# A change to a kernel

A Trainium2 kernel in raw Bass for eight cores. Each change is traced through the code before it is run; then its result is given, and at the end why.

## The inputs

From the reference program:

~~~python
kernel_name = 'mk_flamingo_gated_d2_seqx_r8_7cd373'
~~~

The reference program's inputs, by name, type and shape, before any split over the cores:

~~~text
x: float32 [4, 256, 256]
ctx_512: float32 [4, 256, 64]
g_xattn: float32 [2]
g_ffn: float32 [2]
L0_xattn_q_norm_w: float32 [256]
L0_xattn_k_norm_w: float32 [64]
L0_xattn_w_out: float32 [256, 256]
L0_ffn_w1: float32 [1024, 256]
L0_ffn_b1: float32 [1024]
L0_ffn_w2: float32 [256, 1024]
L0_ffn_b2: float32 [256]
L1_xattn_Wq: float32 [2048, 256]
L1_xattn_w_kc_q: float32 [16, 128, 192]
L1_xattn_w_kc_kv: float32 [16, 128, 64]
L1_xattn_W_qr: float32 [16, 192, 64]
L1_xattn_W_kr: float32 [16, 64, 64]
L1_xattn_Wo: float32 [256, 2048]
L1_ffn_router_w: float32 [64, 256]
L1_ffn_gate_up_proj: float32 [64, 128, 256]
L1_ffn_down_proj: float32 [64, 256, 64]
L1_ffn_shared_gate_w: float32 [64, 256]
L1_ffn_shared_up_w: float32 [64, 256]
L1_ffn_shared_down_w: float32 [256, 64]
L1_ffn_shared_expert_gate_w: float32 [1, 256]
~~~

## The kernel

This version passes the check below. Parts that the changes do not touch are left out, as marked.

~~~python
from contextlib import ExitStack
import numpy as np
import concourse.bass as bass
from concourse import mybir
ALU = mybir.AluOpType
ACT = mybir.ActivationFunctionType
AX = mybir.AxisListType
F32 = mybir.dt.float32
F32R = mybir.dt.float32r
BF16 = mybir.dt.bfloat16
P = 128
CORES = 8
SEQS, T, D = 4, 256, 256
HALVES = T // P
DC = 64
KD = D // P
KT = T // P
EPS = 1e-5
TINY = 1e-5
NEG = -1e30
ROUND = 12582912.0
QH, HD, GROUPS = 16, 16, 4
SETS = QH // GROUPS
STRIP = 2 * HD
HID = 1024
HK = HID // P
HALF = HID // 2
LH, LK, LQ, LR = 16, 128, 192, 64
HP = LH // 2
FCH = 2 * LQ // P
LHALF = LQ // 2
LREST = LHALF - DC
KEYW = 2 * P
# ... lines 34 to 39 left out
GW = KD * 2 * QI
# ... lines 41 to 53 left out
def offsets(table):
    at, out = 0, {}
# ... lines 56 to 61 left out
    own = [np.concatenate([lo[j, :DC], hi[j, :DC]]) for j in range(2)]
    return np.stack([*own, np.concatenate([lo[0, DC:], lo[1, DC:], hi[0, DC:], hi[1, DC:]])])
def shape_constants(half):
# ... lines 65 to 69 left out
        (at, w), into = (tabs[name], c) if name in tabs else (ropes[name], rope)
# ... lines 71 to 84 left out
    scale = f32(HD ** -0.5)
# ... lines 86 to 93 left out
    cos, sin = np.cos(aq), np.sin(aq)
    cross = np.concatenate([sin[:, LHALF:], -sin[:, :LHALF]], -1)
    for name, a in (("cosq", cos), ("sinq", cross)):
# ... lines 97 to 104 stand in the diff
           ("values", 4), ("output", 3), ("turned", 6), ("values", 5), ("output", 4), ("turned", 7), ("values", 6),
           ("output", 5), ("values", 7), ("output", 6), ("output", 7))
ACT_LAST = (("split", 8), ("reduced", 7), ("scores", 6), ("values", 3), ("scores", 7), ("split", 9), ("values", 4),
            ("values", 5), ("values", 6), ("values", 7))
POOL_LAST = (("scaled", 5), ("low", 7), ("scaled", 6), ("scaled", 7), ("low", 8), ("low", 9))
DVE_LAST = (("turned", 4), ("scores", 6), ("scores", 7), ("sums", 6), ("turned", 5), ("sums", 7), ("turned", 6), ("turned", 7))
LAST = HP + 1
# ... lines 112 to 122 stand in the diff
def folds_by(dve, end):
    return sum((n in FOLD_BY_DVE) == dve for n in range(end))
def last_fold_in(bank, end=FOLDS):
# ... lines 126 to 138 left out
def at_step(i, stage):
    p = i - LAG[stage]
    return (p,) if 0 <= p < HP else ()
def in_order(stages, i):
    return [(stage, p) for stage in stages for p in at_step(i, stage)]
class OwnSteps:
    def __init__(self, eng, sem):
        self.eng, self.sem, self.n = eng, sem, 0
# ... lines 147 to 150 left out
def flamingo_core(nc, x, keys_in, queries_in, consts, params, wout, w1, w2, fold_w, query_w, shared, experts, out):
# ... lines 152 to 158 left out
    with ExitStack() as stack:
        def sb(name, shape, dt=F32):
            return stack.enter_context(nc.sbuf_tensor(name, shape, dt))
        def sem(name):
            return stack.enter_context(nc.semaphore(name))
        pair_bank = [stack.enter_context(nc.psum_tensor(f"pair_bank{i}", [P, 2, 512], F32)) for i in range(4)]
        bank = [pair_bank[i // 2][:, i % 2, :] for i in range(8)]
        with ExitStack() as room:
            def rsb(name, shape, dt=F32):
                return room.enter_context(nc.sbuf_tensor(name, shape, dt))
            w_raw, ternary = rsb("w_raw", [P, 2, KD * HID]), rsb("ternary", [P, 2 * KD * HID], BF16)
            fold_raw, query_raw = rsb("fold_raw", [P, FOLD_QUADS * QW]), rsb("query_raw", [P, HP * QRW])
            own_quads = rsb("own_quads", [P, OWN_QUADS * QW])
            qk_room, mout = rsb("qk_room", [P, 3 * GW]), rsb("mout", [P, HP, D])
            qk = qk_room[:, 0:HP * KEYW].rearrange("p (h c) -> p h c", h=HP)
# ... lines 174 to 177 left out
        x_sb, kin, qin = sb("x_sb", [P, D]), sb("kin", [P, KINW]), sb("qin", [P, QINW])
        ctx_sb = kin[:, 0:KT * DC].rearrange("p (i d) -> p i d", d=DC)
        c_sb, par = sb("c_sb", [P, CONSTW]), sb("par", [P, PARW])
        tg = sb("tg", [P, 4])
        stats, mv = sb("stats", [P, 6]), sb("mv", [P, 2])
        var_eps, rstd, minus_rstd, x_sum, sq_sum = (sb(n, [P, 1]) for n in ("var_eps", "rstd", "minus_rstd", "x_sum", "sq_sum"))
        minus_half, squares = sb("minus_half", [P, 1]), sb("squares", [P, D])
        xn = sb("xn", [P, D])
        filler = sb("filler", [P, 2 * T], BF16)
        ones = sb("ones", [P, P])
        table_warm = sb("table_warm", [P, 8])
        def const(name):
            at, w = tabs[name]
            return c_sb[:, at:at + w]
        def param(name):
            for table, room in ((pars, par), (kins, kin), (qins, qin)):
                if name in table:
                    at, w = table[name]
                    return room[:, at:at + w]
        ident = const("ident")
# ... lines 198 to 202 left out
        set_probsT = [probsT_all[:, 2 * n:2 * n + 2].rearrange("p s j k t -> p (s j) k t") for n in range(2)]
        negmax = sb("negmax", [P, QH])
        w1q = ternary[:, 0:KD * HID].rearrange("p (k n) -> p k n", k=KD)
# ... lines 206 to 212 stand in the diff
        keys_c = sb("keys_c", [P, T])
        sh_sb = sb("sh_sb", [P, SHW])
        def lat(p, name):
            room, table, width = (fold_raw, fws, FW) if name in fws else (query_raw, qws, QRW)
            at, w = table[name]
# ... lines 218 to 220 left out
        def quad_place(q, part):
            for *room, count in quad_rooms:
                if q < count:
                    return room[part][:, q * QW:(q + 1) * QW]
                q -= count
        def quad(q):
# ... lines 227 to 232 stand in the diff
        with ExitStack() as room:
            def rsb(name, shape, dt=F32):
                return room.enter_context(nc.sbuf_tensor(name, shape, dt))
# ... lines 236 to 240 left out
            masked = [rsb(f"masked{n}", [P, GROUPS, T]) for n in range(2)]
            v_strips, one_strips = rsb("v_strips", [P, KT, 2, GROUPS, STRIP]), rsb("one_strips", [P, 2, STRIP])
            psum_inv = rsb("psum_inv", [P, P])
# ... lines 244 to 250 stand in the diff
            h_rnd = pre
            hmax2 = rsb("hmax2", [P, 2])
            hstep, hscale, hdeq = (rsb(n, [P, 1]) for n in ("hstep", "hscale", "hdeq"))
            hqT = rsb("hqT", [P, 2, HALF], BF16)
        with ExitStack() as room:
            hT = rsb("hT", [P, KD, P])
# ... lines 257 to 281 left out
        def across(a, n):
            return a.unsqueeze(1).broadcast_to([P, n, a.shape[-1]])
        x_in, kin_in, qin_in, ident_in, causal_in, par_in, c2_in = (
            sem(n) for n in ("x_in", "kin_in", "qin_in", "ident_in", "causal_in", "par_in", "c2_in"))
        w1_in, w2_in, wout_in, sh_in, stored = (sem(n) for n in ("w1_in", "w2_in", "wout_in", "sh_in", "stored"))
        fold_in, query_in = ([sem(f"{n}_in{p}") for p in range(HP)] for n in ("fold", "query"))
        e_in = [sem(f"e_in{q}") for q in range(QUADS)]
        dve_own, pool_own, act_own = sem("dve_own"), sem("pool_own"), sem("act_own")
        ones_ready, tg_ready = sem("ones_ready"), sem("tg_ready")
        k_var, k_root, a_var, a_root, strips_zero, v_ready = (
            sem(n) for n in ("k_var", "k_root", "a_var", "a_root", "strips_zero", "v_ready"))
        kr_ready, q_ready, kT_ready, keysT_sb, qT_ready, qT_sb_dve, qT_sb_act = (
            sem(n) for n in ("kr_ready", "q_ready", "kT_ready", "keysT_sb", "qT_ready", "qT_sb_dve", "qT_sb_act"))
        scores_ready, negmax_ready, exp_done, pT_ready, pT_sb_dve, pT_sb_act, sums_ready, pv_done = (
            sem(n) for n in ("scores_ready", "negmax_ready", "exp_done", "pT_ready", "pT_sb_dve", "pT_sb_act", "sums_ready",
                             "pv_done"))
        oT_sb, wout_done, x1_done = (sem(n) for n in ("oT_sb", "wout_done", "x1_done"))
# ... lines 299 to 312 stand in the diff
            sem(n) for n in ("ls_ready", "lneg_ready", "lexp_done", "linv_ready", "lscaled", "lpT_ready", "lpT_sb", "lpv_done"))
        ctxT_sb, lout_done = sem("ctxT_sb"), sem("lout_done")
        d_var, d_root, xd_ready, hTd_ready, hTd_dve, hTd_act = (
            sem(n) for n in ("d_var", "d_root", "xd_ready", "hTd_ready", "hTd_dve", "hTd_act"))
        logits_ready, rmax_ready, rexp_done, sgate_done = (
            sem(n) for n in ("logits_ready", "rmax_ready", "rexp_done", "sgate_done"))
        gate_ready, silu_done, act_ready, actT_ready, actT_sb, down_done, x4_done = (
            sem(n) for n in ("gate_ready", "silu_done", "act_ready", "actT_ready", "actT_sb", "down_done", "x4_done"))
        e_hi_ready, e_lo_pool, e_lo_dve, hT_hi_ready, hT_lo_ready = (
            sem(n) for n in ("e_hi_ready", "e_lo_pool", "e_lo_dve", "hT_hi_ready", "hT_lo_ready"))
        block = stack.enter_context(nc.Block())
        @block.sync
        def _(sp):
# ... lines 326 to 331 left out
            sp.dma_start(w_raw[:, 0], w1).then_inc(w1_in, 16)
            sp.dma_start(w_raw[:, 1], w2).then_inc(w2_in, 16)
            sp.dma_start(wout_sb[:], wout).then_inc(wout_in, 16)
            for p in range(1, 4):
                fold_weights(p)
            sp.dma_start(par[:], params).then_inc(par_in, 16)
            for p in range(4, HP):
                fold_weights(p)
            sp.dma_start(c_sb[:, CONSTS_EARLY:], consts[:, CONSTS_EARLY:]).then_inc(c2_in, 16)
            for p in range(HP):
                sp.dma_start(query_raw[:, p * QRW:(p + 1) * QRW], query_w[p]).then_inc(query_in[p], 16)
            sp.dma_start(sh_sb[:], shared).then_inc(sh_in, 16)
# ... lines 344 to 350 stand in the diff
                    sp.wait_ge(lq_ready, ((q - raw.stop - FOLD_QUADS + 1) * QW - 1) // QRW + 1)
                sp.dma_start(quad(q), experts[q]).then_inc(e_in[q], 16)
            sp.wait_ge(x4_done, 1)
            sp.dma_start(out, x_sb[:]).then_inc(stored, 16)
            sp.wait_ge(stored, 16)
        @block.gpsimd
        def _(g):
            own = OwnSteps(g, pool_own)
            nc.gpsimd.memset(filler[:], 1.0).then_inc(ones_ready, 1)
            nc.gpsimd.memset(ones[:], 1.0).then_inc(ones_ready, 1)
# ... lines 361 to 385 left out
            for n in range(2):
                nc.gpsimd.tensor_copy(v_strips[:, :, n, :, n * HD:(n + 1) * HD], ctx_sb.rearrange("p i (g d) -> p i g d", d=HD)
# ... lines 388 to 397 stand in the diff
            g.wait_ge(w_scale_ready, 2)
            nc.gpsimd.tensor_scalar(w_raw[:, 1], w_raw[:, 1], w_scale[:, 1:2], ROUND, ALU.mult, ALU.add).then_inc(w_rounded, 1)
            g.wait_ge(x1_done, 1)
            nc.gpsimd.tensor_tensor(x_biased[:], x_sb[:], b2_gain[:], ALU.add).then_inc(x_biased_ready, 1)
            g.wait_ge(c2_in, 16)
            half = DC // 2
            cosk = const("cosk").rearrange("p (i d) -> p i d", d=DC)
            sink = const("sink").rearrange("p (i d) -> p i d", d=DC)
            for lo, other in ((0, half), (half, 0)):
                nc.gpsimd.tensor_tensor(kvtmp[:, :, lo:lo + half], ctx_sb[:, :, other:other + half],
                                        sink[:, :, lo:lo + half], ALU.mult)
# ... lines 409 to 419 stand in the diff
                    split_low(nc.gpsimd, n // 2, c * CHUNK, (c + 1) * CHUNK).then_inc(e_lo_pool, 1)
            def add_turned(p):
                if p < HP - 1:
# ... lines 423 to 443 left out
        def root(act, var_ready, root_ready):
            act.wait_ge(var_ready, 1)
            nc.scalar.activation(rstd[:], var_eps[:], ACT.Sqrt).then_inc(root_ready, 1)
        warmed = []
        def warm(func):
            n = len(warmed)
            warmed.append(func)
            nc.scalar.activation(table_warm[:, n:n + 1], ones[:, 0:1], func)
# ... lines 452 to 464 left out
        def _(act):
# ... lines 466 to 476 left out
            def copy_folds(point):
                for n in folds_at(point, False):
                    act.wait_ge(folded, n + 1)
                    home, src = fold_home(n)
                    nc.scalar.copy(home, src).then_inc(fold_act, 1)
# ... lines 482 to 484 left out
            nc.scalar.copy(qT[:, 2:4].rearrange("p s t -> p (s t)"), bank[6][:, 0:2 * P]).then_inc(qT_sb_act, 1)
            def exps(s):
                if s >= 2:
                    act.wait_ge(pT_ready, 2 * (s - 1))
                for g in range(GROUPS):
                    at = GROUPS * s + g
                    act.wait_ge(negmax_ready, at + 1)
                    nc.scalar.activation(set_probs[s % 2][:, g], masked[s % 2][:, g], ACT.Exp, bias=negmax[:, at:at + 1],
                                         scale=-1.0).then_inc(exp_done, 1)
            def evacuate_pT(s):
                act.wait_ge(pT_ready, 2 * s + 2)
                if s >= 2:
                    act.wait_ge(pv_done, s - 1)
# ... lines 498 to 507 stand in the diff
                    exps(s)
                if s == 0:
                    copy_folds("scores")
# ... lines 511 to 515 left out
            copy_folds("attn")
            def signs(n, rounded, lo, hi):
# ... lines 518 to 544 stand in the diff
                act.wait_ge(lneg_ready, p + 1)
                if p >= 4:
                    act.wait_ge(lpT_ready, p - 3)
                for j in range(2):
                    h = 2 * p + j
                    last = nc.scalar.activation(probs[p % 4][:, j], pair_bank[scores_pair(p)][:, j, 0:T], ACT.Exp, bias=lneg[:, h:h + 1],
                                                accum_out=lsum[:, h:h + 1])
# ... lines 552 to 562 left out
            def evacuate_ctx(p):
# ... lines 564 to 566 left out
                nc.scalar.copy(ctxT[p % 2][:], bank[values_bank(p)][:, 0:P]).then_inc(ctxT_sb, 1)
            def split_high(q, half):
                act.wait_ge(e_in[q], 16)
                if 5 <= q < 7:
                    act.wait_ge(qr_ready, HP)
                if 7 <= q < HI_SLOTS:
                    act.wait_ge(lout_done, HP)
                if q >= HI_SLOTS:
                    act.wait_ge(gate_ready, q - HI_SLOTS + 2)
                cols = slice(half * GW // 2, (half + 1) * GW // 2)
                nc.scalar.copy(quad_hi(q)[:, cols], quad(q)[:, cols]).then_inc(e_hi_ready, 1)
            stages_act = {"heads": evacuate_heads, "scores": exps_c, "values": evacuate_ctx, "reduced": evacuate_q}
# ... lines 579 to 586 stand in the diff
            nc.scalar.activation(squares[:], xn[:], ACT.Square, accum_out=sq_sum[:]).then_inc(d_var, 1)
            act.wait_ge(hTd_ready, 2)
            nc.scalar.copy(hT[:, 1], bank[4][:, 0:P]).then_inc(hTd_act, 1)
            act.wait_ge(hTd_dve, 1)
            act.wait_ge(hTd_act, 1)
            nc.scalar.copy(hT_hi[:].rearrange("p k t -> p (k t)"), hT[:].rearrange("p k t -> p (k t)")).then_inc(hT_hi_ready, 1)
            act.wait_ge(rmax_ready, 1)
            nc.scalar.activation(rexp[:], bank[6][:, 0:E], ACT.Exp, bias=rmax[:, 0:1], scale=rstd[:]).then_inc(rexp_done, 1)
            act.wait_ge(d_root, 2)
            nc.scalar.activation(sgate[:], bank[6][:, E:RW], ACT.Exp, scale=minus_rstd[:]).then_inc(sgate_done, 1)
# ... lines 597 to 626 left out
        def _(pe):
# ... lines 628 to 638 left out
            def copied_out(b, end=FOLDS):
                n = last_fold_in(b, end)
                if n is not None:
                    copy_done(n)
            def copy_done(n):
                by_dve = n in FOLD_BY_DVE
                pe.wait_ge(fold_dve if by_dve else fold_act, folds_by(by_dve, n + 1))
            def folds(point):
# ... lines 647 to 663 stand in the diff
                for _ in range(count):
                    nc.tensor.matmul(free_bank, filler[:, 0:P], filler[:], start=True, stop=True)
# ... lines 666 to 679 left out
            def scores(s):
# ... lines 681 to 690 left out
            def turn_probs(s, half):
                if s >= 1:
                    pe.wait_ge((pT_sb_dve, pT_sb_act)[half], s)
                dst = bank[4 + half].rearrange("p (j k t) -> p j k t", j=2, k=KT)
# ... lines 695 to 700 left out
            def sums_or_values(s, part):
                c, n = divmod(s, 2)
                if s == 0:
                    pe.wait_ge(v_ready, 4)
                    copied_out(6, FOLDED["scores"])
                if s == 2:
                    pe.wait_ge(negmax_ready, QH)
                pe.wait_ge(pT_sb_dve, s + 1)
                pe.wait_ge(pT_sb_act, s + 1)
                for k in range(KT):
                    for g in range(GROUPS):
                        stationary = one_strips[:, n] if part == 0 else v_strips[:, k, n, g]
                        last = nc.tensor.matmul((sums_place, nums_place)[part](c)[strip(g)], stationary,
                                                set_probsT[n][:, g, k], start=n == 0 and k == 0 and (part == 0 or c == 1),
                                                stop=(n == 1 and k == KT - 1), skip_group_check=True)
                if part == 1:
                    last.then_inc(pv_done, 1)
                elif n == 1:
                    last.then_inc(sums_ready, 1)
            def values(s):
                for part in range(2):
                    sums_or_values(s, part)
            scores(0)
            folds("scores")
            keep_clock(WARM["scores"], bank[5])
# ... lines 726 to 750 stand in the diff
                last = nc.tensor.matmul(bank[1][:, 0:D], oT[:, k], wout_sb[:, k], start=(k == 0), stop=(k == KD - 1))
                if k == 0:
# ... lines 753 to 812 stand in the diff
                wq = lat(p, "wq").rearrange("p (k j l) -> p k j l", k=KD, j=2)
                for j in range(2):
                    for dk in range(KD):
# ... lines 816 to 818 left out
            def queries(p):
                pe.wait_ge(heads_sb, p + 1)
                before = last_user(query_bank, p)
# ... lines 822 to 828 stand in the diff
                for c in range(4):
                    rows = slice(c * LREST, (c + 1) * LREST)
                    last = nc.tensor.matmul(dst[rows, 2 * P:3 * P], w[:, 2 * P + c * LREST:2 * P + (c + 1) * LREST], q[:, c % 2],
                                            start=True, stop=True)
                last.then_inc(lq_ready, 1)
            def reduced(p):
# ... lines 835 to 839 left out
                dst = bank[reduced_bank(p)]
# ... lines 841 to 849 left out
            def scores_c(p):
                if p == 0:
                    copied_out(0)
                    copied_out(1)
                    pe.wait_ge(keys_c_sb, 1)
                pe.wait_ge(q_pair_sb, p + 1)
                if p == HP - 1:
                    pe.wait_ge(heads_sb, HP)
# ... lines 858 to 862 left out
                last.then_inc(ls_ready, 1)
            def turn_probs_c(p):
# ... lines 865 to 870 stand in the diff
                        last = nc.tensor.transpose(dst[:, j, k], probs[p % 4][:, j, k * P:(k + 1) * P], ident)
                last.then_inc(lpT_ready, 1)
            def values_c(p):
# ... lines 874 to 876 left out
                elif p == HP - 1:
                    pe.wait_ge(q_pair_sb, HP)
# ... lines 879 to 885 left out
            def output(p):
# ... lines 887 to 890 left out
                nc.tensor.matmul(bank[3][:, 0:D], ctxT[p % 2][:], mout[:, p], start=(p == 0), stop=(p == HP - 1)
                                 ).then_inc(lout_done, 1)
# ... lines 893 to 900 stand in the diff
            pe.wait_ge(xd_ready, 1)
            for k in range(KD):
                nc.tensor.transpose(bank[5 - k][:, 0:P], xn[:, k * P:(k + 1) * P], ident).then_inc(hTd_ready, 1)
# ... lines 904 to 906 left out
            router = sha("router").rearrange("p (k e) -> p k e", k=KD)
# ... lines 908 to 934 left out
            def turn_act(n):
                pe.wait_ge(act_ready, n + 1)
                dst = bank[4 + n % 2]
# ... lines 938 to 945 left out
            def down(n):
# ... lines 947 to 951 left out
                for c in range(2):
                    at = GW + c * D
# ... lines 954 to 968 left out
        def statistics(own, var_ready):
            own(nc.vector.bn_stats(stats[:], x_sb[:]))
            own(nc.vector.bn_aggr(mv[:], stats[:]))
            nc.vector.tensor_scalar(var_eps[:], mv[:, 1:2], EPS, None, ALU.add).then_inc(var_ready, 1)
        def normalised(own, dve, root_ready, done):
            dve.wait_ge(root_ready, 1)
            own(nc.vector.reciprocal(rstd[:], rstd[:]))
            nc.vector.tensor_scalar(xn[:], x_sb[:], mv[:, 0:1], rstd[:], ALU.subtract, ALU.mult).then_inc(done, 1)
        @block.vector
        def _(dve):
# ... lines 979 to 1006 left out
            def maxima(s):
# ... lines 1008 to 1012 left out
                for g in range(GROUPS):
                    at = GROUPS * s + g
# ... lines 1015 to 1021 left out
            def normalise_sets(c):
# ... lines 1023 to 1027 left out
                nc.vector.tensor_tensor(oT[:, c], nums_place(c), psum_inv[:], ALU.mult).then_inc(oT_sb, 1)
            def copy_folds(point):
                for n in folds_at(point, True):
# ... lines 1031 to 1040 stand in the diff
                nc.vector.reciprocal(w_scale[:, n:n + 1], w_mean[:, n:n + 1]).then_inc(w_scale_ready, 1)
            maxima(0)
            copy_folds("scores")
            for s in range(SETS):
# ... lines 1045 to 1077 stand in the diff
                nc.vector.scalar_tensor_tensor(out=pre[:, n], in0=bank[n], scalar=adeq[:],
                                               in1=param("b1")[:, n * HALF:(n + 1) * HALF],
                                               op0=ALU.mult, op1=ALU.add).then_inc(pre_ready, 1)
# ... lines 1081 to 1083 left out
            dve.wait_ge(gelu_done, 2)
            own(nc.vector.tensor_reduce(hmax2[:, 1:2], hid[:, 1], AX.X, ALU.max, apply_absolute_value=True))
            own(nc.vector.tensor_scalar(hstep[:], hmax2[:, 1:2], hmax2[:, 0:1], 1.0 / 127.0, ALU.max, ALU.mult))
# ... lines 1087 to 1109 stand in the diff
                    dve.wait_ge(roped, p - 1)
                    dve.wait_ge(qr_ready, p - 1)
                src = bank[query_bank(p)][:, 0:FCH * P].rearrange("p (f t) -> p f t", f=FCH)
# ... lines 1113 to 1116 left out
                nc.vector.tensor_tensor(partner[low], src[high], sinq[high], ALU.mult).then_inc(lq_turned, 1)
                if p == HP - 1:
                    dve.wait_ge(lq_turned, HP)
                    nc.vector.tensor_tensor(mine[:], mine[:], partner[:], ALU.add).then_inc(last_roped, 1)
# ... lines 1121 to 1185 left out
def laid_out(f):
# ... lines 1187 to 1213 left out
    router = np.concatenate([f["L1_ffn_router_w"], f["L1_ffn_shared_expert_gate_w"]], 0)
# ... lines 1215 to 1227 left out
    queries, kw = rows(f["g_xattn"], f["g_ffn"], f["L0_xattn_q_norm_w"]), rows(f["L0_xattn_k_norm_w"])
# ... lines 1229 to 1245 left out
~~~

## The check

Each version is built for the chip and then run in the instruction-level simulator with its race detector on. The run must end, and the outputs must be finite and agree with the reference within bounds. A version can fail by a data race, a semaphore race, a deadlock, NaN or inf, wrong values, a read of memory that it has not written, or a refusal by the build. The simulator fills memory that was never written with NaN and refuses most reads of bytes that still belong to an earlier tile.

## Change 1, to the kernel above

~~~diff
--- before.py
+++ after.py
@@ -97,8 +97,8 @@
         put(name, pair_order(np.stack([a.T, a.T])).transpose(1, 0, 2))
     return c, rope
 LAG = {"heads": 0, "split": 1, "queries": 1, "reduced": 2, "scores": 3, "sums": 3, "scaled": 4, "turned": 5, "values": 6, "output": 7}
-PE_ORDER = ("heads", "turned", "scores", "queries", "output", "values", "reduced")
-ACT_ORDER = ("heads", "split", "scores", "values", "reduced")
+PE_ORDER = ("heads", "turned", "scores", "queries", "folds", "output", "values", "reduced")
+ACT_ORDER = ("heads", "folds", "split", "scores", "values", "reduced")
 POOL_ORDER = ("scaled", "queries")
 DVE_ORDER = ("turned", "scores", "queries", "sums")
 PE_LAST = (("turned", 4), ("scores", 6), ("reduced", 7), ("values", 3), ("scores", 7), ("output", 2), ("turned", 5),
@@ -112,11 +112,12 @@
 SPLIT_AT = {q - 1: q for q in range(AHEAD, QUADS)}
 FOLD_KINDS = ("keys", "output")
 FOLDS = HP * len(FOLD_KINDS)
-FOLDED = {"scores": 2, "attn": 3, "norm": 7, "h1": 12, "turned": 13, "y": 16}
+FOLDED = {"scores": 2, "attn": 3, "norm": 6, "aT": 7, "h1": 11, "y": 13, "step 2": 15, "step 3": 16}
 POINTS = list(FOLDED)
-FOLD_BANK = (7, 6, 7, 3, 4, 5, 7, 6, 3, 7, 0, 1, 6, 3, 0, 6)
-FOLD_BY_DVE = (0, 5, 6, 9, 10, 11, 15)
-WARM = {"start": 18, "scores": 1, "attn": 1, "norm": 1, "gelu": 2, "y": 1, "router": 3}
+FOLD_BANK = (7, 6, 7, 3, 4, 5, 7, 6, 3, 7, 2, 0, 3, 0, 1, 4)
+FOLD_BY_DVE = (0, 12)
+TURNED_BANK = (4, 5, 0, 1)
+WARM = {"start": 18, "scores": 1, "attn": 0, "norm": 0, "gelu": 3, "y": 0, "router": 3}
 def folds_before(point):
     n = POINTS.index(point)
     return FOLDED[POINTS[n - 1]] if n else 0
@@ -206,7 +207,8 @@
         w2q = ternary[:, KD * HID:].rearrange("p (k n) -> p k n", k=HK)
         w_abs = sb("w_abs", [P, 4])
         w_mean, w_scale = sb("w_mean", [P, 2]), sb("w_scale", [P, 2])
-        unround = sb("unround", [P, 1])
+        unround, rounding = sb("unround", [P, 1]), sb("rounding", [P, 1])
+        spread = sb("spread", [P, P])
         w2_gain, b2_gain = sb("w2_gain", [P, 1]), sb("b2_gain", [P, D])
         kvtmp = sb("kvtmp", [P, KT, DC])
         kv_r = sb("kv_r", [P, KT, 2 * DC])
@@ -227,6 +229,8 @@
             return quad_place(q, 0)
         def quad_lo(q):
             return quad_place(q, 1)
+        def spare_columns(n):
+            return mout[:, n:n + 2].rearrange("p h c -> p (h c)")
         def sha(name):
             at, w = shas[name]
             return sh_sb[:, at:at + w]
@@ -244,7 +248,7 @@
             oT = rsb("oT", [P, KD, P])
             wout_sb = rsb("wout_sb", [P, KD, D])
         with ExitStack() as room:
-            maxc, guard, step, ascale, adeq = (rsb(n, [P, 1]) for n in ("maxc", "guard", "step", "ascale", "adeq"))
+            maxc, step, ascale, adeq = (rsb(n, [P, 1]) for n in ("maxc", "step", "ascale", "adeq"))
             x_biased, a_rnd = rsb("x_biased", [P, D]), rsb("a_rnd", [P, D])
             aT = rsb("aT", [P, KD, P], BF16)
             pre, hid = rsb("pre", [P, 2, HALF]), rsb("hid", [P, 2, HALF])
@@ -299,14 +303,16 @@
         w_abs_act, w_abs_dve, w_sum_ready, w_scale_ready, w_rounded, unround_ready, wq_ready, x_biased_ready = (
             sem(n) for n in ("w_abs_act", "w_abs_dve", "w_sum_ready", "w_scale_ready", "w_rounded", "unround_ready", "wq_ready",
                              "x_biased_ready"))
-        b_var, b_root, a_rnd_ready, aT_ready, aT_sb = (
-            sem(n) for n in ("b_var", "b_root", "a_rnd_ready", "aT_ready", "aT_sb"))
+        xb_ready, b_var, b_root, a_rnd_ready, aT_ready, aT_sb = (
+            sem(n) for n in ("xb_ready", "b_var", "b_root", "a_rnd_ready", "aT_ready", "aT_sb"))
+        w_folded = sem("w_folded")
         h1_ready, pre_ready, gelu_done, h_rnd_ready, hT_turned, hqT_dve, hqT_act, y_ready, x2_done = (
             sem(n) for n in ("h1_ready", "pre_ready", "gelu_done", "h_rnd_ready", "hT_turned", "hqT_dve", "hqT_act",
                              "y_ready", "x2_done"))
         kv_ready, kvT_ready, keys_c_sb = (sem(n) for n in ("kv_ready", "kvT_ready", "keys_c_sb"))
         folded, fold_act, fold_dve = sem("folded"), sem("fold_act"), sem("fold_dve")
-        c_var, c_root, xc_ready, hT_ready, hT_sb = (sem(n) for n in ("c_var", "c_root", "xc_ready", "hT_ready", "hT_sb"))
+        c_var, xc_ready, hT_ready, hT_dve, hT_act, spread_ready, deviations, tables_ready = (
+            sem(n) for n in ("c_var", "xc_ready", "hT_ready", "hT_dve", "hT_act", "spread_ready", "deviations", "tables_ready"))
         heads_ready, heads_sb, lq_ready, lq_turned, roped, last_roped, qr_ready, q_pair_sb = (
             sem(n) for n in ("heads_ready", "heads_sb", "lq_ready", "lq_turned", "roped", "last_roped", "qr_ready", "q_pair_sb"))
         ls_ready, lneg_ready, lexp_done, linv_ready, lscaled, lpT_ready, lpT_sb, lpv_done = (
@@ -344,7 +350,7 @@
             raw = range(OWN_QUADS, OWN_QUADS + RAW_QUADS)
             for q in range(QUADS):
                 if q in raw:
-                    sp.wait_ge(wq_ready, 2)
+                    sp.wait_ge(wq_ready, KD + 1)
                 elif raw.stop <= q < raw.stop + FOLD_QUADS:
                     sp.wait_ge(folded, len(FOLD_KINDS) * min(((q - raw.stop + 1) * QW - 1) // FW + 1, HP))
                 elif q >= raw.stop + FOLD_QUADS:
@@ -388,10 +394,33 @@
                                       ).then_inc(v_ready, 1)
                 nc.gpsimd.memset(one_strips[:, n, n * HD:(n + 1) * HD], 1.0).then_inc(v_ready, 1)
             nc.gpsimd.memset(unround[:], -ROUND).then_inc(unround_ready, 1)
+            nc.gpsimd.memset(rounding[:], ROUND).then_inc(unround_ready, 1)
+            def half_absolutes(dst, raw, spare):
+                own(nc.gpsimd.tensor_scalar(dst, raw, 0.0, -NEG, ALU.max, ALU.min))
+                own(nc.gpsimd.tensor_scalar(spare, raw, 0.5, 1.0, ALU.mult, ALU.mult))
+                own(nc.gpsimd.tensor_tensor(dst, dst, spare, ALU.subtract))
+            def fold_half(columns):
+                w = columns.shape[-1] // 2
+                return nc.gpsimd.tensor_tensor(columns[:, 0:w], columns[:, 0:w], columns[:, w:], ALU.add)
+            def inverse_deviation(sum_ready, root_ready):
+                g.wait_ge(sum_ready, 1)
+                own(nc.gpsimd.tensor_scalar(var_eps[:], sq_sum[:], 1.0 / D, D * D * EPS, ALU.mult, ALU.add))
+                last = nc.gpsimd.tensor_tensor(rstd[:], var_eps[:], minus_half[:], ALU.pow)
+                last.then_inc(root_ready, 1)
+            q = HID // 2
+            g.wait_ge(w1_in, 16)
+            half_absolutes(spare_columns(4), w_raw[:, 0, 2 * q:3 * q], spare_columns(6))
+            half_absolutes(spare_columns(6), w_raw[:, 0, 3 * q:4 * q], spare_columns(2))
+            own(nc.gpsimd.tensor_tensor(spare_columns(4), spare_columns(4), spare_columns(6), ALU.add))
+            fold_half(spare_columns(4)).then_inc(w_folded, 1)
+            g.wait_ge(w2_in, 16)
+            half_absolutes(spare_columns(6), w_raw[:, 1, 3 * q:4 * q], spare_columns(2))
+            fold_half(spare_columns(6)).then_inc(w_folded, 1)
             g.wait_ge(w_scale_ready, 1)
             for n in range(KD):
                 cols = w_raw[:, 0, n * HID:(n + 1) * HID]
                 nc.gpsimd.tensor_scalar(cols, cols, w_scale[:, 0:1], ROUND, ALU.mult, ALU.add).then_inc(w_rounded, 1)
+            inverse_deviation(b_var, b_root)
             g.wait_ge(par_in, 16)
             g.wait_ge(tg_ready, 1)
             own(nc.gpsimd.tensor_tensor(b2_gain[:], param("b2"), tg[:, 2:3].broadcast_to([P, D]), ALU.mult))
@@ -409,11 +438,10 @@
             own(nc.gpsimd.tensor_tensor(kv_r[:, :, 0:DC], ctx_sb, cosk, ALU.mult))
             own(nc.gpsimd.tensor_tensor(kv_r[:, :, 0:DC], kv_r[:, :, 0:DC], kvtmp[:], ALU.add))
             nc.gpsimd.tensor_copy(kv_r[:, :, DC:2 * DC], kv_r[:, :, 0:DC]).then_inc(kv_ready, 1)
-            def inverse_deviation(sum_ready, root_ready):
-                g.wait_ge(sum_ready, 1)
-                own(nc.gpsimd.tensor_scalar(var_eps[:], sq_sum[:], 1.0 / D, D * D * EPS, ALU.mult, ALU.add))
-                last = nc.gpsimd.tensor_tensor(rstd[:], var_eps[:], minus_half[:], ALU.pow)
-                last.then_inc(root_ready, 1)
+            g.wait_ge(c_var, 1)
+            own(nc.gpsimd.tensor_scalar(var_eps[:], sq_sum[:], 1.0 / D, D * D * EPS, ALU.mult, ALU.add))
+            own(nc.gpsimd.tensor_tensor(rstd[:], var_eps[:], minus_half[:], ALU.pow))
+            nc.gpsimd.tensor_scalar(spread[:], ident, rstd[:], 0.0, ALU.mult, ALU.add).then_inc(spread_ready, 1)
             def low_of_half(n):
                 g.wait_ge(e_hi_ready, n + 1)
                 for c in range(2 * (n % 2), 2 * (n % 2) + 2):
@@ -498,10 +526,12 @@
                 nc.scalar.copy(set_probsT[s % 2][:, 2:4].rearrange("p g k t -> p (g k t)"), bank[5]).then_inc(pT_sb_act, 1)
             def absolutes(n):
                 act.wait_ge(w1_in, 16)
-                spare = qk[:, HP // 2:].rearrange("p h c -> p (h c)")[:, 0:HID]
+                cols = (HID, 3 * HID // 2)[n]
+                spare = qk[:, 2:].rearrange("p h c -> p (h c)")[:, 0:cols]
                 if n > 0:
+                    act.wait_ge(w2_in, 16)
                     act.wait_ge(w_abs_act, n)
-                nc.scalar.activation(spare, w_raw[:, 0, n * HID:(n + 1) * HID], ACT.Abs, accum_out=w_abs[:, n:n + 1]
+                nc.scalar.activation(spare, w_raw[:, n, 0:cols], ACT.Abs, accum_out=w_abs[:, 2 * n:2 * n + 1]
                                      ).then_inc(w_abs_act, 1)
             for s in range(SETS + 1):
                 if s < SETS:
@@ -518,27 +548,31 @@
                 act.wait_ge(w_rounded, rounded)
                 return nc.scalar.activation(ternary[:, n * KD * HID + lo:n * KD * HID + hi], w_raw[:, n, lo:hi], ACT.Sign,
                                             bias=unround[:])
-            act.wait_ge(unround_ready, 1)
-            signs(0, 1, 0, HID)
+            warm(ACT.Gelu)
+            def squared(ready, done):
+                act.wait_ge(ready, 1)
+                nc.scalar.activation(squares[:], xn[:], ACT.Square, accum_out=sq_sum[:]).then_inc(done, 1)
+            act.wait_ge(unround_ready, 2)
+            signs(0, 1, 0, HID).then_inc(wq_ready, 1)
+            squared(xb_ready, b_var)
             signs(0, 2, HID, KD * HID).then_inc(wq_ready, 1)
-            warm(ACT.Sqrt)
-            act.wait_ge(b_var, 1)
-            nc.scalar.activation(guard[:], var_eps[:], ACT.Sqrt, scale=(TINY / 127.0) ** 2)
-            root(act, b_var, b_root)
+            act.wait_ge(w_abs_act, 2)
             copy_folds("norm")
-            warm(ACT.Gelu)
+            copy_folds("aT")
             for n in range(2):
                 act.wait_ge(pre_ready, n + 1)
                 nc.scalar.activation(hid[:, n], pre[:, n], ACT.Gelu).then_inc(gelu_done, 1)
+            signs(1, KD + 1, 0, KD * HID).then_inc(wq_ready, 1)
             copy_folds("h1")
-            signs(1, KD + 1, 0, KD * HID).then_inc(wq_ready, 1)
-            act.wait_ge(hT_turned, 2)
-            nc.scalar.activation(hqT[:, 1], bank[5], ACT.Copy, bias=-ROUND).then_inc(hqT_act, 1)
-            warm(ACT.Sqrt)
-            copy_folds("turned")
+            for n in range(2):
+                act.wait_ge(hT_turned, 2 * n + 2)
+                nc.scalar.activation(hqT[:, n, D:2 * D], bank[TURNED_BANK[2 * n + 1]][:, 0:D], ACT.Copy, bias=-ROUND
+                                     ).then_inc(hqT_act, 1)
             act.wait_ge(kvT_ready, 1)
-            nc.scalar.copy(keys_c[:], bank[5][:, 0:T]).then_inc(keys_c_sb, 1)
-            root(act, c_var, c_root)
+            nc.scalar.copy(keys_c[:], bank[1][:, 0:T]).then_inc(keys_c_sb, 1)
+            squared(xc_ready, c_var)
+            act.wait_ge(hT_ready, 2)
+            nc.scalar.copy(hT[:, 1], bank[5][:, 0:P]).then_inc(hT_act, 1)
             copy_folds("y")
             warm(ACT.Exp)
             def exps_c(p):
@@ -579,8 +613,12 @@
             stages_act["split"] = lambda n: split_high(*divmod(n, 2))
             for i in range(LAST):
                 for stage in ACT_ORDER:
-                    for p in at_step(i, stage):
-                        stages_act[stage](p)
+                    if stage == "folds":
+                        if f"step {i}" in FOLDED:
+                            copy_folds(f"step {i}")
+                    else:
+                        for p in at_step(i, stage):
+                            stages_act[stage](p)
             for stage, p in ACT_LAST:
                 stages_act[stage](p)
             act.wait_ge(xd_ready, 1)
@@ -647,17 +685,23 @@
                 for n in range(folds_before(point), FOLDED[point]):
                     p, kind = n // len(FOLD_KINDS), FOLD_KINDS[n % len(FOLD_KINDS)]
                     pe.wait_ge(fold_in[p], 16)
-                    if FOLD_BANK[n] in (2, 3):
-                        pe.wait_ge(negmax_ready, QH)
+                    if FOLD_BANK[n] == 3:
+                        pe.wait_ge(oT_sb, KD)
                     if FOLD_BANK[n] == 6 and point == "scores":
                         pe.wait_ge(qT_sb_act, 1)
                     elif FOLD_BANK[n] == 6:
                         pe.wait_ge(aT_sb, 1)
-                    if FOLD_BANK[n] in (4, 5):
+                    if FOLD_BANK[n] in (4, 5) and point == "norm":
                         pe.wait_ge(pT_sb_dve, SETS)
                         pe.wait_ge(pT_sb_act, SETS)
-                    if FOLD_BANK[n] in (0, 1):
-                        pe.wait_ge(pre_ready, 2)
+                    elif FOLD_BANK[n] == 4:
+                        pe.wait_ge(tables_ready, 1)
+                    if FOLD_BANK[n] == 0:
+                        pe.wait_ge(hqT_dve, 2)
+                    if FOLD_BANK[n] == 1:
+                        pe.wait_ge(keys_c_sb, 1)
+                    if FOLD_BANK[n] == 2:
+                        pe.wait_ge(w_scale_ready, 2)
                     copied_out(FOLD_BANK[n], n)
                     {"keys": fold_keys, "output": fold_output}[kind](p, fold_home(n)[1]).then_inc(folded, 1)
             def keep_clock(count, free_bank):
@@ -726,25 +770,30 @@
             scores(1)
             def weight_sum(n):
                 pe.wait_ge(ones_ready, 2)
-                pe.wait_ge((w_abs_act, w_abs_dve)[n], 2)
-                if n == 1:
+                pe.wait_ge(w_abs_act, n + 1)
+                pe.wait_ge(w_abs_dve, n + 1)
+                if n == 0:
+                    pe.wait_ge(negmax_ready, QH)
+                else:
                     pe.wait_ge(w_scale_ready, 1)
-                for half in range(2):
-                    at = 2 * n + half
-                    last = nc.tensor.matmul(bank[2][:, n:n + 1], ones[:], w_abs[:, at:at + 1], start=(half == 0), stop=(half == 1))
+                for i, at in enumerate((2 * n, 2 * n + 1, 2 * n + 1)):
+                    last = nc.tensor.matmul(bank[2][:, n:n + 1], ones[:], w_abs[:, at:at + 1], start=(i == 0), stop=(i == 2))
                 last.then_inc(w_sum_ready, 1)
             for s in range(SETS + 1):
                 if s < SETS:
                     turn_probs(s, 0)
                     turn_probs(s, 1)
+                if s == 1:
+                    sums_or_values(0, 0)
                 if s + 2 < SETS:
                     scores(s + 2)
-                if 1 <= s < SETS - 1:
-                    values(s - 1)
-            for part in range(2):
-                for s in (SETS - 2, SETS - 1):
-                    sums_or_values(s, part)
+                if s == 1:
+                    sums_or_values(0, 1)
+                if s == 2:
+                    values(1)
+            values(2)
             weight_sum(0)
+            values(3)
             pe.wait_ge(wout_in, 16)
             for k in range(KD):
                 pe.wait_ge(oT_sb, k + 1)
@@ -753,60 +802,65 @@
                     folds("attn")
                     keep_clock(WARM["attn"], bank[5])
             last.then_inc(wout_done, 1)
-            weight_sum(1)
             folds("norm")
-            pe.wait_ge(oT_sb, 2)
-            keep_clock(WARM["norm"], bank[0])
             pe.wait_ge(a_rnd_ready, 1)
             for k in range(KD):
                 last = nc.tensor.transpose(bank[6][:, k * P:(k + 1) * P], a_rnd[:, k * P:(k + 1) * P], ident)
             last.then_inc(aT_ready, 1)
+            weight_sum(1)
+            folds("aT")
             pe.wait_ge(aT_sb, 1)
-            for n in range(2):
-                if n == 0:
-                    pe.wait_ge(wq_ready, 1)
-                for k in range(KD):
+            pe.wait_ge(x1_done, 1)
+            for k in range(KD):
+                pe.wait_ge(wq_ready, k + 1)
+                for n in range(2):
                     last = nc.tensor.matmul(bank[n], aT[:, k], w1q[:, k, n * HALF:(n + 1) * HALF],
                                             start=(k == 0), stop=(k == KD - 1))
-                last.then_inc(h1_ready, 1)
+                    if k == KD - 1:
+                        last.then_inc(h1_ready, 1)
             folds("h1")
-            keep_clock(WARM["gelu"], bank[2])
+            pe.wait_ge(pre_ready, 2)
+            keep_clock(WARM["gelu"], bank[0])
             for bank_next in (4, 5):
-                copied_out(bank_next)
-            for n in range(2):
+                copied_out(bank_next, FOLDED["h1"])
+            pe.wait_ge(pre_ready, 2)
+            for quarter in range(4):
+                n, at = divmod(quarter, 2)
                 pe.wait_ge(h_rnd_ready, n + 1)
-                for c in range(HK // 2):
-                    last = nc.tensor.transpose(bank[4 + n][:, c * P:(c + 1) * P], h_rnd[:, n, c * P:(c + 1) * P], ident)
+                for c in range(2):
+                    cols = slice((2 * at + c) * P, (2 * at + c + 1) * P)
+                    last = nc.tensor.transpose(bank[TURNED_BANK[quarter]][:, c * P:(c + 1) * P], h_rnd[:, n, cols], ident)
                 last.then_inc(hT_turned, 1)
-            folds("turned")
-            pe.wait_ge(wq_ready, 2)
-            pe.wait_ge(hqT_dve, 1)
+            pe.wait_ge(wq_ready, KD + 1)
+            copied_out(2, FOLDED["h1"])
             for c in range(HK):
+                if c % 2 == 0:
+                    quarter = c // 2
+                    pe.wait_ge((hqT_dve, hqT_act)[quarter % 2], quarter // 2 + 1)
                 n, at = c // (HK // 2), c % (HK // 2) * P
-                if c == HK // 2:
-                    pe.wait_ge(hqT_act, 1)
                 last = nc.tensor.matmul(bank[2][:, 0:D], hqT[:, n, at:at + P], w2q[:, c],
                                         start=(c == 0), stop=(c == HK - 1))
             last.then_inc(y_ready, 1)
             pe.wait_ge(kv_ready, 1)
             for i in range(KT):
-                last = nc.tensor.transpose(bank[5][:, i * P:(i + 1) * P], kv_r[:, i, 0:2 * DC], ident)
+                last = nc.tensor.transpose(bank[1][:, i * P:(i + 1) * P], kv_r[:, i, 0:2 * DC], ident)
             last.then_inc(kvT_ready, 1)
             folds("y")
-            copied_out(7)
-            keep_clock(WARM["y"], bank[7])
             pe.wait_ge(xc_ready, 1)
-            pe.wait_ge(hqT_dve, 1)
             for k in range(KD):
-                last = nc.tensor.transpose(bank[4][:, k * P:(k + 1) * P], xn[:, k * P:(k + 1) * P], ident)
-            last.then_inc(hT_ready, 1)
+                nc.tensor.transpose(bank[4 + k][:, 0:P], xn[:, k * P:(k + 1) * P], ident).then_inc(hT_ready, 1)
+            def spread_deviations():
+                pe.wait_ge(spread_ready, 1)
+                nc.tensor.matmul(bank[4][:, 0:P], ones[:], spread[:], start=True, stop=True).then_inc(deviations, 1)
             def heads(p):
                 pe.wait_ge(query_in[p], 16)
                 if p == 0:
-                    pe.wait_ge(hT_sb, 1)
+                    pe.wait_ge(hT_dve, 1)
+                    pe.wait_ge(hT_act, 1)
+                    copied_out(7, FOLDED["y"])
                 else:
                     if p == 1:
-                        copied_out(3)
+                        copied_out(3, FOLDED["y"])
                     before = last_user(heads_bank, p)
                     if before is not None:
                         pe.wait_ge(heads_sb, before + 1)
@@ -822,7 +876,9 @@
                 if before is not None:
                     pe.wait_ge(lq_turned, before + 1)
                 elif p == 1:
-                    pe.wait_ge(keys_c_sb, 1)
+                    pe.wait_ge(hT_act, 1)
+                else:
+                    pe.wait_ge(xc_ready, 1)
                 w, q, dst = lat(p, "wkcq"), q_heads[p % 2], bank[query_bank(p)]
                 for j in range(2):
                     nc.tensor.matmul(dst[:, j * P:(j + 1) * P], w[:, j * P:(j + 1) * P], q[:, j], start=True, stop=True)
@@ -865,6 +921,8 @@
                 pe.wait_ge(lscaled, p + 1)
                 if p >= 1:
                     pe.wait_ge(lpT_sb, p)
+                else:
+                    copied_out(4)
                 dst = bank[4].rearrange("p (j k t) -> p j k t", j=2, k=KT)
                 for j in range(2):
                     for k in range(KT):
@@ -893,8 +951,15 @@
             stages = {"heads": heads, "queries": queries, "reduced": reduced, "scores": scores_c, "turned": turn_probs_c,
                       "values": values_c, "output": output}
             for i in range(LAST):
-                for stage, p in in_order(PE_ORDER, i):
-                    stages[stage](p)
+                for stage in PE_ORDER:
+                    if stage == "folds":
+                        if f"step {i}" in FOLDED:
+                            folds(f"step {i}")
+                        if i == 0:
+                            spread_deviations()
+                    else:
+                        for p in at_step(i, stage):
+                            stages[stage](p)
             for stage, p in PE_LAST:
                 stages[stage](p)
             keep_clock(WARM["router"], bank[0])
@@ -1031,10 +1096,10 @@
                     dve.wait_ge(folded, n + 1)
                     home, src = fold_home(n)
                     nc.vector.tensor_copy(home, src).then_inc(fold_dve, 1)
-            def w2_absolutes(n):
-                dve.wait_ge(w2_in, 16)
-                nc.vector.tensor_reduce(w_abs[:, 2 + n:3 + n], w_raw[:, 1, n * HID:(n + 1) * HID], AX.X, ALU.add,
-                                        apply_absolute_value=True).then_inc(w_abs_dve, 1)
+            def sum_absolutes(n):
+                dve.wait_ge(w_folded, n + 1)
+                nc.vector.tensor_reduce(w_abs[:, 2 * n + 1:2 * n + 2], spare_columns((4, 6)[n])[:, 0:D], AX.X, ALU.add
+                                        ).then_inc(w_abs_dve, 1)
             def weight_scale(n):
                 dve.wait_ge(w_sum_ready, n + 1)
                 own(nc.vector.tensor_scalar(w_mean[:, n:n + 1], bank[2][:, n:n + 1], 1.0 / (D * HID), TINY, ALU.mult, ALU.max))
@@ -1045,33 +1110,34 @@
                 if s + 1 < SETS:
                     maxima(s + 1)
                 if s == SETS - 1:
+                    sum_absolutes(0)
                     normalise_sets(0)
                 evacuate_pT(s)
-                if s == SETS - 2:
-                    w2_absolutes(0)
+            weight_scale(0)
             normalise_sets(1)
-            weight_scale(0)
-            w2_absolutes(1)
             dve.wait_ge(wout_done, 1)
             nc.vector.scalar_tensor_tensor(out=x_sb[:], in0=bank[1][:, 0:D], scalar=tg[:, 0:1], in1=x_sb[:],
-                                           op0=ALU.mult, op1=ALU.add).then_inc(x1_done, 1)
+                                           op0=ALU.mult, op1=ALU.add, accum_out=x_sum[:]).then_inc(x1_done, 1)
             dve.wait_ge(x1_done, 1)
-            statistics(own, b_var)
-            own(nc.vector.tensor_scalar(xn[:], x_sb[:], mv[:, 0:1], None, ALU.subtract))
+            def centred(done):
+                nc.vector.scalar_tensor_tensor(out=xn[:], in0=x_sb[:], scalar=float(D), in1=x_sum[:].broadcast_to([P, D]),
+                                               op0=ALU.mult, op1=ALU.subtract).then_inc(done, 1)
+            centred(xb_ready)
+            dve.wait_ge(xb_ready, 1)
             own(nc.vector.tensor_reduce(maxc[:], xn[:], AX.X, ALU.max, apply_absolute_value=True))
-            dve.wait_ge(b_root, 1)
-            own(nc.vector.tensor_scalar(step[:], maxc[:], 1.0 / 127.0, guard[:], ALU.mult, ALU.max))
-            nc.vector.reciprocal(rstd[:], rstd[:])
+            own(nc.vector.tensor_scalar(step[:], maxc[:], 1.0 / 127.0, D * TINY * EPS ** 0.5 / 127.0, ALU.mult, ALU.max))
             own(nc.vector.reciprocal(ascale[:], step[:]))
-            nc.vector.tensor_scalar(a_rnd[:], xn[:], ascale[:], ROUND, ALU.mult, ALU.add).then_inc(a_rnd_ready, 1)
-            own(nc.vector.tensor_scalar(adeq[:], step[:], rstd[:], w_mean[:, 0:1], ALU.mult, ALU.mult))
-            weight_scale(1)
-            dve.wait_ge(tg_ready, 1)
-            own(nc.vector.tensor_scalar(w2_gain[:], w_mean[:, 1:2], tg[:, 2:3], None, ALU.mult))
+            dve.wait_ge(unround_ready, 2)
+            nc.vector.scalar_tensor_tensor(out=a_rnd[:], in0=xn[:], scalar=ascale[:], in1=rounding[:].broadcast_to([P, D]),
+                                           op0=ALU.mult, op1=ALU.add).then_inc(a_rnd_ready, 1)
+            sum_absolutes(1)
             dve.wait_ge(aT_ready, 1)
             nc.vector.tensor_scalar(aT[:].rearrange("p k t -> p (k t)"), bank[6][:, 0:D], -ROUND, None, ALU.add
                                     ).then_inc(aT_sb, 1)
-            copy_folds("norm")
+            weight_scale(1)
+            dve.wait_ge(tg_ready, 1)
+            dve.wait_ge(b_root, 1)
+            own(nc.vector.tensor_scalar(adeq[:], step[:], rstd[:], w_mean[:, 0:1], ALU.mult, ALU.mult))
             dve.wait_ge(par_in, 16)
             for n in range(2):
                 dve.wait_ge(h1_ready, n + 1)
@@ -1087,23 +1153,28 @@
             own(nc.vector.reciprocal(hscale[:], hstep[:]))
             for n in range(2):
                 nc.vector.tensor_scalar(h_rnd[:, n], hid[:, n], hscale[:], ROUND, ALU.mult, ALU.add).then_inc(h_rnd_ready, 1)
+            for n in range(2):
+                dve.wait_ge(hT_turned, 2 * n + 1)
+                nc.vector.tensor_scalar(hqT[:, n, 0:D], bank[TURNED_BANK[2 * n]][:, 0:D], -ROUND, None, ALU.add).then_inc(hqT_dve, 1)
+            own(nc.vector.tensor_scalar(w2_gain[:], w_mean[:, 1:2], tg[:, 2:3], None, ALU.mult))
             own(nc.vector.tensor_scalar(hdeq[:], hstep[:], w2_gain[:], None, ALU.mult))
-            dve.wait_ge(hT_turned, 1)
-            nc.vector.tensor_scalar(hqT[:, 0], bank[4], -ROUND, None, ALU.add).then_inc(hqT_dve, 1)
-            copy_folds("h1")
-            copy_folds("turned")
             dve.wait_ge(y_ready, 1)
             dve.wait_ge(x_biased_ready, 1)
             own(nc.vector.scalar_tensor_tensor(out=x_sb[:], in0=bank[2][:, 0:D], scalar=hdeq[:], in1=x_biased[:],
-                                               op0=ALU.mult, op1=ALU.add))
-            statistics(own, c_var)
-            normalised(own, dve, c_root, xc_ready)
+                                               op0=ALU.mult, op1=ALU.add, accum_out=x_sum[:]))
+            centred(xc_ready)
             dve.wait_ge(hT_ready, 1)
-            nc.vector.tensor_copy(hT[:].rearrange("p k t -> p (k t)"), bank[4][:, 0:D]).then_inc(hT_sb, 1)
+            nc.vector.tensor_copy(hT[:, 0], bank[4][:, 0:P]).then_inc(hT_dve, 1)
             copy_folds("y")
             cosq = const("cosq").rearrange("p (f t) -> p f t", f=FCH)
             sinq = const("sinq").rearrange("p (f t) -> p f t", f=FCH)
             dve.wait_ge(c2_in, 16)
+            dve.wait_ge(deviations, 1)
+            for name in ("cosq", "sinq"):
+                table = const(name).rearrange("p (f t) -> p f t", f=FCH)
+                last = nc.vector.tensor_tensor(table, table, across(bank[4][:, 0:P], FCH), ALU.mult)
+            last.then_inc(tables_ready, 1)
+            dve.wait_ge(tables_ready, 1)
             def turn(p):
                 dve.wait_ge(lq_ready, p + 1)
                 if p >= 2:
~~~

### Trace

1. Hunks in order.
 - Tables: a `folds` stage in PE and ACT orders, new `FOLDED`, `FOLD_BANK`, `FOLD_BY_DVE = (0, 12)`, `TURNED_BANK`, `WARM`.
 - Buffers: `rounding`, `spread`, `spare_columns` (a view of `mout`); `guard` leaves.
 - Semaphores: `xb_ready`, `w_folded`, `hT_dve`/`hT_act`, `spread_ready`, `deviations`, `tables_ready`; `c_root` and `hT_sb` leave.
 - SP: raw quads wait for `wq_ready` 3.
 - Pool: part of the weight absolutes, first and second inverse deviations, `spread`.
 - ACT: absolutes, squares, signs, quarter copies.
 - PE: fold waits, weight sums, value order, h1 loop, quarters, `spread_deviations`, bank waits.
 - DVE: folded sums, `centred`, quarter copies, scaling of `cosq`/`sinq`.

2. Absolutes. `w_raw[:, n]` holds KD*HID = 2048 columns. For w1, ACT takes 0:1024 and Pool 1024:1536 and 1536:2048. For w2, ACT takes 0:1536 and Pool 1536:2048. Nothing is missed. Pool forms max(x,0) - x/2 = |x|/2, so the sum is half, and `(2 * n, 2 * n + 1, 2 * n + 1)` adds that column twice. ACT writes `w_abs` columns 0 and 2, DVE columns 1 and 3. Values close.

3. Scratch. ACT's spare is `qk[:, 2:]`, exactly 6*256 = 1536 columns. Key folds 0 and 2 go to heads 0 and 1, outside it; fold 4 is copied after `act.wait_ge(w_abs_act, 2)`. Could ACT's copy of output fold 5 into `mout[:, 2]` meet Pool's spare? Pool waits on its own steps for the last use of `spare_columns(2)` before it signals `w_rounded`, and `signs(0, 1, ...)` waits for that. Fold 9 (`mout[:, 4]`) and fold 13 (`mout[:, 6]`) are copied after `pre_ready`, which follows both DVE sums. Closed, taking the homes as `mout[:, p]` and `qk[:, p]` (`fold_home` is left out).

4. In-place rounding of `w_raw`. w1 rounding waits for `w_scale_ready` 1, which follows `w_abs_act` 1 and `w_abs_dve` 1 through PE. w2 rounding waits for 2, likewise. Raw quads wait for `wq_ready` 3: increments come from signs(0,1), signs(0,2) and signs(1), all on ACT. That closes it.

5. Attention order on PE. s=1: turns of set 1, sums(0), scores(3), nums(0). s=2: turns, sums(1), nums(1). s=3: turns. Then sums(2), nums(2), `weight_sum(0)`, sums(3), nums(3). sums(0) needs `pT_sb_dve` 1 and `pT_sb_act` 1; `turn_probs(1)` already waited for those. ACT's evacuation of set 3 needs `pv_done` 2, given at PE's s=2. No cycle.

6. Does nums(2), now between sums(2) and sums(3), clear the sums' bits? The start flag is `(part == 0 or c == 1)`: for c=0 nums rides on the bits that sums cleared, so they share a bank; for c=1 nums starts by itself. By the Trainium skill's PSUM page a start clears the whole bank over its quadrants, so a shared bank at c=1 would lose sums(2). The place functions are left out; the special case for c=1 points to separate banks, yet does not prove it. Left as a residual risk.

7. `weight_sum(0)` in bank 2 waits for `negmax_ready` QH, so score reads there are done. `weight_sum(1)` waits for `w_scale_ready` 1, after DVE's read of column 0; its start only clears bits. DVE meets `sum_absolutes(0)`, `normalise_sets(0)`, `evacuate_pT(3)`, `weight_scale(0)`; of these PE needs only the first for `weight_sum(0)`. No deadlock.

8. First norm. `accum_out=x_sum[:]` then `dve.wait_ge(x1_done, 1)`, so the read is ordered. xn = D*x - sum = D(x-m). `sq_sum` = D^3 var; `var_eps` = D^2(var+eps); `rstd` = 1/(D sqrt(var+eps)), correct for this xn. The guard becomes a constant floor, relevant only to nearly constant rows. Pool's second write of `rstd` follows `c_var`, thus `xc_ready`, thus DVE's `adeq`. ACT's second write of `squares` is ordered through `b_var`, `b_root` and `pre_ready`.

9. h1. Bank 1 was read for x1; the new `pe.wait_ge(x1_done, 1)` covers it. `wq_ready` 1 and 2 match k=0 and k=1. ACT gives the second only after `squared(xb_ready, b_var)`; `xb_ready` needs `wout_done`, already issued by PE. Pool's `b_var` wait comes after both w1 roundings. No cycle.

10. Folds. "norm": 3,4,5 in banks 3,4,5. "aT": 6 in 7, behind fold 2's copy. "h1": 7,8,9,10 in 6,3,7,2; 10 waits for `w_scale_ready` 2, and y's matmuls for `copied_out(2, 11)`. "y": 11 in bank 0 after `hqT_dve` 2, 12 in bank 3 behind 8. "step 2": 13 in 0, 14 in 1 after `keys_c_sb`. "step 3": 15 in 4 after `tables_ready`. ACT copies all but 0 and 12, at the same points, and DVE keeps calls at "scores" and "y". `scores_c(0)` at i=3 precedes fold 15 but needs only 13 and 14. `turn_probs_c(0)` at i=5 waits through `copied_out(4)`. All 16 happen. Waits in `reduced` are left out.

11. Quarters. Banks 4,5,0,1; DVE takes quarters 0 and 2 at `hT_turned` 1 and 3, ACT 1 and 3 at 2 and 4. Filler in bank 0 waits for `pre_ready` 2. Banks 4 and 5 wait for folds 4 and 5. The y loop waits for each quarter, so kvT in bank 1 follows `hqT_act` 2. h_rnd slices (2*at+c)*P cover 0..511. Closed.

12. Second norm. xn is unscaled; bank 4 goes to DVE, bank 5 to ACT, and `heads(0)` waits for both. Then ones.T @ (ident*rstd) gives rstd[t] in every partition of bank 4, after `hT_dve`. `across(..., FCH)` is [P, 3, P], matching the tables; one PSUM input is legal on DVE. `tables_ready` precedes every turn, and the projections are linear, so scaling both tables normalises the query. Pool's read of `ident` is ordered through the chain back to PE's transposes. `queries(0)` waits for `xc_ready`, after bank 2's read; `queries(1)` for `hT_act`, bank 5.

13. Operands. Pool touches only SBUF. `minus_half` is used earlier than before, its writer is left out. `spread` adds 512 bytes and `rounding` 4; the total cannot be formed.

14. Weighing. No printed line gives a fault. The riskiest new access is the matmul into bank 4 for the deviations, closed by `pe.wait_ge(hT_dve, 1)` before it and `tables_ready` after it. What remains is the c=1 bank question of step 6 and unseen waits. The forecast is that the version passes.

Verdict before the run: it passes the check (chance of passing: 77 in 100).

### Result

The version passed the check.

## Why change 1 passed

A near version failed with a data race:

~~~text
RaceCondition: Single-core race (core 0)
READ(w_raw) without proper synchronization with prior op WRITE(w_raw) that updates e_in5 to 16, but this READ only waited on e_in5 >= 0. The prior op is SDMA packets on HWDGE queue of SP (qSPDynamicHW) engines 0,1,2,3,4,5,6,7,8,9,10,11,12,13,14,15 (#30 on engine 0).
Prior Instruction I-84 :  SP DMACopy wait:S[wq_ready]>=2 out=[dt.float32@w_raw_set+1536:[[4096, 128], [1, 1536]]] in=[dt.float32@experts_set+983040:[[1536, 128], [1, 1536]]] queue=qSPDynamicHW mode=Copy oob_is_err=True cce_op=AluOpType.bypass single_packet=False ant_dge_precooked=True  update:S[e_in5]+=16
[cut]
~~~

From that version to this one:

~~~diff
--- before.py
+++ after.py
@@ -351,5 +351,5 @@
             for q in range(QUADS):
                 if q in raw:
-                    sp.wait_ge(wq_ready, 2)
+                    sp.wait_ge(wq_ready, KD + 1)
                 elif raw.stop <= q < raw.stop + FOLD_QUADS:
                     sp.wait_ge(folded, len(FOLD_KINDS) * min(((q - raw.stop + 1) * QW - 1) // FW + 1, HP))
~~~

This change splits the w1 signs into two increments of `wq_ready` and leaves one for w2. `signs(0, 1, 0, HID)` gives 1, `signs(0, 2, HID, KD * HID)` gives 2 and `signs(1, KD + 1, 0, KD * HID)` gives 3. Before the change only the last two calls existed as increments, so `sp.wait_ge(wq_ready, 2)` meant that `w_raw` was fully read. Now 2 means only that w1 is done, and `sp.wait_ge(wq_ready, KD + 1)`, which is 3, restores the old meaning.

The near version kept 2. Its message shows I-84 waiting for `S[wq_ready]>=2` and writing 1536 columns from `w_raw_set+1536`, so columns 1536 to 3071. `w_raw[:, 1]` begins at column 2048, so 1024 of its columns are overwritten while w2 work may still be pending. The message cuts the reader's name. It is likely Pool's w2 rounding or ACT's `signs(1, ...)`, neither of which waits for `e_in5`.

With 3, ACT's last read of `w_raw` is complete. Through `w_rounded` the Pool rounding is complete too, and through `w_scale_ready` so are the reads that formed the weight sums. The rule comes from the code: a threshold that alone guards an overwrite must be no lower than the increments up to the last reader. The message confirms it.

The trace in hindsight. Step 4 decided the case: it counted the three `wq_ready` increments and matched them to the raw quads' wait of 3. It did not say that the old threshold of 2 would have been met after w1 alone.

Step 6 rested on left-out place functions. The pass settles it for the simulator: if nums and sums shared a bank at c=1, the start of nums(2) would clear the bits and sums(3) would overwrite sums(2). Step 3 guessed the fold homes, step 10 left the waits in `reduced` open, and step 13 left the writer of `minus_half` and the space total open. The pass leaves no failure from any of these in the simulator; a chip was not run.

To carry over. When a change splits a producer's work so that one semaphore gains an increment, recount every wait on that semaphore, above all a DMA that reuses the buffer the last increment's instruction reads.
